# A change to a kernel

A Trainium2 kernel in Tile for eight cores. Each change is traced through the code before it is run; then its result is given, and at the end why.

## The inputs

From the reference program:

~~~python
kernel_name = 'mk_adaln_d1_jaxref_r8_9987db'
~~~

The reference program's inputs, by name, type and shape, before any split over the cores:

~~~text
L0_attn_x: bfloat16 [2, 1024, 128]
L0_attn_w_down_q: bfloat16 [64, 128]
L0_attn_w_down_kv: bfloat16 [64, 128]
L0_attn_w_up_q: bfloat16 [1024, 64]
L0_attn_w_up_k: bfloat16 [1024, 64]
L0_attn_w_up_v: bfloat16 [1024, 64]
L0_attn_w_out: bfloat16 [128, 1024]
L0_attn_ln_scale: bfloat16 [128]
L0_attn_ln_bias: bfloat16 [128]
L0_ffn_gate_w: bfloat16 [128, 8]
L0_ffn_gate_b: bfloat16 [8]
L0_ffn_w1: bfloat16 [8, 128, 512]
L0_ffn_b1: bfloat16 [8, 512]
L0_ffn_w2: bfloat16 [8, 512, 128]
L0_ffn_b2: bfloat16 [8, 128]
L0_c: bfloat16 [2, 128]
L0_wmod: bfloat16 [128, 768]
~~~

## The kernel

This version passes the check below.

~~~python
import numpy as np
import concourse.bass as bass
from concourse import mybir
F32 = mybir.dt.float32
BF = mybir.dt.bfloat16
H16 = mybir.dt.float16
AF = mybir.ActivationFunctionType
OP = mybir.AluOpType
AX = mybir.AxisListType
ALPHA = 0.42
C0 = 30.0
def input_shard_spec():
    return {
        "L0_attn_x": ("core_a", ("core_b", "hbm"), None),
        "L0_c": ("core_a", None),
        "L0_attn_w_up_q": ("hbm", None),
        "L0_attn_w_up_k": ("hbm", None),
        "L0_attn_w_up_v": ("hbm", None),
        "L0_attn_w_out": (None, "hbm"),
    }
def _rope_table():
    inv = 1.0 / 10000.0 ** (np.arange(0, 64, 2, dtype=np.float32) / 64)
    fr = np.outer(np.arange(1024, dtype=np.float32), inv)
    cos = np.concatenate([np.cos(fr), np.cos(fr)], -1)[:, ::2]
    sin = np.concatenate([np.sin(fr), np.sin(fr)], -1)[:, ::2]
    tab = np.zeros((4, 128, 512), np.float16)
    for b in range(4):
        col = np.arange(256)
        tok = 256 * b + 2 * (col % 128) + col // 128
        for p in range(128):
            d = p % 64
            tab[b, p, :256] = cos[tok, d // 2]
            tab[b, p, 256:] = sin[tok, d // 2] * (1.0 if d % 2 else -1.0)
    return tab.reshape(512, 512)
def _consts():
    c = np.zeros((128, 128 + 128 + 32), np.float16)
    c[:, :128] = np.eye(128)
    perm = np.zeros((128, 128))
    for i in range(128):
        perm[i, i ^ 1] = 1
    c[:, 128:256] = perm
    for p in range(128):
        for i in range(4):
            c[p, 256 + i * 8 + 2 * i + p // 64] = 1
    return c
def kernel(tc, ins, outs):
    nc = tc.nc
    out = outs[0]
    tab_d = nc.inline_tensor(_rope_table(), name="rope_tab")
    con_d = nc.inline_tensor(_consts(), name="con_tab")
    groups = [list(range(8))]
    from contextlib import ExitStack
    with ExitStack() as es:
        P = es.enter_context(tc.sbuf_pool(name="persist", bufs=1))
        W = es.enter_context(tc.sbuf_pool(name="work", bufs=3))
        PB = es.enter_context(tc.sbuf_pool(name="pbuf", bufs=4))
        ps = es.enter_context(tc.psum_pool(name="ps", bufs=2))
        po = es.enter_context(tc.psum_pool(name="po", bufs=2))
        pm = es.enter_context(tc.psum_pool(name="pm", bufs=2))
        def T(shape, dt, name):
            return P.tile(shape, dt, name=name)
        X = T([128, 2, 128], BF, "X")
        ccol = T([128, 1], BF, "ccol")
        wmod = T([128, 768], BF, "wmod")
        wd = T([128, 128], BF, "wd")
        con = T([128, 288], H16, "con")
        lnsb = T([128, 2], BF, "lnsb")
        wqk = T([128, 4, 128], BF, "wqk")
        nc.sync.dma_start(out=X[:], in_=ins["L0_attn_x"][:, :, :].rearrange("b (p t) d -> p (b t) d", p=128))
        nc.scalar.dma_start(out=ccol[:], in_=ins["L0_c"][:, :].rearrange("o d -> d o"))
        nc.gpsimd.dma_start(out=wd[0:64, :], in_=ins["L0_attn_w_down_q"][:, :])
        nc.sync.dma_start(out=con[:], in_=con_d[:, :])
        nc.gpsimd.dma_start(out=wd[64:128, :], in_=ins["L0_attn_w_down_kv"][:, :])
        nc.scalar.dma_start(out=wmod[:], in_=ins["L0_wmod"][:, :])
        nc.sync.dma_start(out=wqk[:, :, 0:64], in_=ins["L0_attn_w_up_q"][:, :].rearrange("(n p) c -> p n c", p=128))
        nc.gpsimd.dma_start(out=lnsb[:, 0:1], in_=ins["L0_attn_ln_scale"][:].unsqueeze(1))
        nc.gpsimd.dma_start(out=lnsb[:, 1:2], in_=ins["L0_attn_ln_bias"][:].unsqueeze(1))
        nc.sync.dma_start(out=wqk[:, :, 64:128], in_=ins["L0_attn_w_up_k"][:, :].rearrange("(n p) c -> p n c", p=128))
        nc.scalar.preload_act_table_set("natural_log_exp_and_others")
        pid = nc.partition_id()
        r4 = pid % 4
        blocks = [r4, 3 - (r4 + 2) % 4, (r4 + 2) % 4, 3 - r4]
        slots = [nc.s_assert_within(pid - r4 + b, 0, 7) for b in blocks]
        px = slots[1]
        CS = T([128, 4, 512], H16, "CS")
        for i in range(4):
            nc.sync.dma_start(out=CS[:, i, :], in_=tab_d[bass.ds(blocks[i] * 128, 128), :])
        wv = T([128, 4, 64], BF, "wv")
        wo = T([128, 512], BF, "wo")
        ET = mybir.EngineType
        es.enter_context(tc.manual_schedule(engines={ET.PE, ET.Activation, ET.DVE, ET.Pool}))
        QK = T([128, 8, 1536], H16, "QK")
        CK = T([128, 8, 66], H16, "CK")
        dum = T([128, 512], H16, "dum")
        nc.vector.memset(dum[:], 0.0)
        nc.gpsimd.memset(QK[64:128, :, 256:512], 8.0 * C0 / 63.0)
        nc.gpsimd.memset(CK[:], 1.0)
        nc.gpsimd.memset(QK[64:128, :, 512:768], -1.0)
        nc.vector.memset(QK[64:128, :, 0:256], -1.0)
        eps = T([128, 1], F32, "eps")
        nc.vector.memset(eps[:], 1e-5)
        tiny = T([128, 1], F32, "tiny")
        nc.vector.memset(tiny[:], 1e-18)
        lna = T([128, 1], F32, "lna")
        nc.vector.memset(lna[:], float(np.log(ALPHA / np.sqrt(128.0))))
        idh = con[:, 0:128]
        idb = T([128, 128], BF, "idb")
        pmb = T([128, 128], BF, "pmb")
        sel = T([128, 4, 8], BF, "sel")
        dps = po.tile([128, 512], F32, name="o")
        def warm(n, dst):
            for _ in range(n):
                nc.tensor.matmul(dst, dum[:, 0:128], dum[:], start=True, stop=True)
        warm(8, dps[:])
        def stats(src, nm):
            st = P.tile([128, 2, 6], F32, name=nm + "s")
            mv = P.tile([128, 2, 2], F32, name=nm + "v")
            rs = P.tile([128, 2], F32, name=nm + "r")
            for t in range(2):
                nc.vector.bn_stats(st[:, t, :], src[:, t, :])
            for t in range(2):
                nc.vector.bn_aggr(mv[:, t, :], st[:, t, :])
            nc.scalar.activation(rs[:], mv[:, :, 1], AF.Ln, bias=eps[:])
            nc.scalar.activation(rs[:], rs[:], AF.Exp, scale=-0.5)
            return mv, rs
        sl = T([128, 4], F32, "sl")
        nc.scalar.activation(sl[:, 0:1], ccol[:], AF.Exp, scale=-1.0)
        mv, rs = stats(X, "l1")
        nc.vector.tensor_scalar(sl[:, 1:2], sl[:, 0:1], 1.0, None, OP.add)
        nc.vector.reciprocal(sl[:, 2:3], sl[:, 1:2])
        sbc = T([128, 128], H16, "sbc")
        nc.vector.tensor_scalar(sbc[:], ccol[:].broadcast_to([128, 128]), sl[:, 2:3], None, OP.mult)
        mps = ps.tile([128, 1024], F32, name="s")
        nc.tensor.matmul(mps[:, 0:512], sbc[:], wmod[:, 0:512], start=True, stop=True)
        nc.tensor.matmul(mps[:, 512:768], sbc[:], wmod[:, 512:768], start=True, stop=True)
        warm(2, dps[:])
        MOD = T([128, 6, 128], F32, "MOD")
        a1h = T([128, 128], H16, "a1h")
        sah = T([128, 128], H16, "sah")
        H = T([128, 2, 128], H16, "H")
        z = T([128, 2, 128], H16, "z")
        nc.scalar.activation(a1h[:], mps[:, 128:256], AF.Identity, bias=1.0)
        nc.scalar.copy(sah[:], mps[:, 0:128])
        nc.vector.tensor_copy(idb[:], con[:, 0:128])
        for t in range(2):
            nc.vector.tensor_scalar(z[:, t, :], X[:, t, :], mv[:, t, 0:1], rs[:, t:t + 1], OP.subtract, OP.mult)
        nc.vector.tensor_copy(pmb[:], con[:, 128:256])
        nc.vector.tensor_tensor(z[:], z[:], a1h[:].unsqueeze(1).broadcast_to([128, 2, 128]), OP.mult)
        nc.vector.tensor_tensor(H[:], z[:], sah[:].unsqueeze(1).broadcast_to([128, 2, 128]), OP.add)
        wdp = pm.tile([128, 512], F32, name="m")
        wdpb = wdp[:].bitcast(BF)
        nc.tensor.transpose(wdpb[:, 0:128], wd[:], idb[:])
        wdT = T([128, 128], H16, "wdT")
        nc.scalar.copy(wdT[:], wdpb[:, 0:128])
        lns32 = T([128, 1], F32, "lns32")
        nc.scalar.copy(lns32[:], lnsb[:, 0:1])
        wdTs = T([128, 128], H16, "wdTs")
        nc.scalar.activation(wdTs[:], wdpb[:, 0:128], AF.Copy, scale=lns32[:])
        cbp = pm.tile([128, 512], F32, name="m")
        nc.tensor.matmul(cbp[:, 0:1], wdT[:], lnsb[:, 1:2], start=True, stop=True)
        cbias = T([128, 1], F32, "cbias")
        nc.scalar.copy(cbias[:], cbp[:, 0:1])
        WT = []
        wps = []
        for idm in (idb, pmb):
            pp = pm.tile([128, 512], F32, name="m")
            pb = pp[:].bitcast(BF)
            for i in range(4):
                nc.tensor.transpose(pb[:, i * 128:(i + 1) * 128], wqk[:, i, :], idm[:])
            wps.append(pb)
        WQ, WK, WQs, WKs = (T([128, 512], H16, n) for n in ("WQ", "WK", "WQs", "WKs"))
        nc.gpsimd.memset(WK[0:64, :], 0.0)
        nc.gpsimd.memset(WQ[64:128, :], 0.0)
        nc.gpsimd.memset(WKs[0:64, :], 0.0)
        nc.gpsimd.memset(WQs[64:128, :], 0.0)
        nc.scalar.copy(WK[64:128, :], wps[0][64:128, 0:512])
        warm(6, dps[:])
        mv, rs = stats(H, "l2")
        nc.vector.tensor_copy(sel[:].rearrange("p a b -> p (a b)"), con[:, 256:288])
        n2 = T([128, 2, 128], H16, "n2")
        nc.scalar.copy(WQ[0:64, :], wps[0][0:64, 0:512])
        nc.scalar.copy(WKs[64:128, :], wps[1][64:128, 0:512])
        nc.scalar.copy(WQs[0:64, :], wps[1][0:64, 0:512])
        nc.scalar.copy(MOD[:, 2:6].rearrange("p a b -> p (a b)"), mps[:, 256:768])
        pp = pm.tile([128, 512], F32, name="m")
        pb = pp[:].bitcast(H16)
        for t in range(2):
            nc.vector.tensor_scalar(n2[:, t, :], H[:, t, :], mv[:, t, 0:1], rs[:, t:t + 1], OP.subtract, OP.mult)
            nc.tensor.transpose(pb[:, t * 128:(t + 1) * 128], n2[:, t, :], idh)
        warm(2, dps[:])
        hT = T([128, 256], H16, "hT")
        nc.vector.tensor_copy(hT[:], pb[:, 0:256])
        cT = T([128, 4, 256], H16, "cT")
        pp = pm.tile([128, 512], F32, name="m")
        nc.tensor.matmul(pp[:, 0:256], wdTs[:], hT[:], start=True, stop=True)
        warm(2, dps[:])
        nc.vector.tensor_scalar(cT[:, 0, :], pp[:, 0:256], cbias[:], None, OP.add)
        every = T([128, 8, 256], H16, "every")
        with tc.collective(replica_groups=groups, shared_outs=[every[:]], sems=1) as cc:
            (recv,) = cc.sems
            cc.remote_dma_broadcast_einops(every[:], cT[:, 0, :], remote_sem=recv, repeat="R p f -> S p R f")
            cc.wait_inc(recv, 16, acquire=[every[:]])
        nc.gpsimd.memset(QK[64:128, :, 1024:1536], -1.0)
        nc.gpsimd.memset(QK[64:128, :, 768:1024], 8.0 * C0 / 63.0)
        def ckblock(bs):
            pp = pm.tile([128, 512], F32, name="m")
            pb = pp[:].bitcast(H16)
            n = 2 * len(bs)
            for j in range(n):
                nc.tensor.transpose(pb[:, j * 64:(j + 1) * 64], cT[64:128, bs[j // 2], (j % 2) * 128:(j % 2) * 128 + 128], idh[64:128, 64:128])
            nc.vector.tensor_copy(CK[:, 2 * bs[0]:2 * bs[0] + n, 0:64], pb[:, 0:64 * n].rearrange("p (a b) -> p a b", a=n))
        TT = {}
        def half(i, b, j):
            ws = slice(128 * i, 128 * i + 128)
            if j == 0:
                TT[i, b] = W.tile([128, 2, 512], H16, name="t")
            isq, bb = (j == 1, b) if b < 2 else (False, 2 + j)
            pa = pm.tile([128, 512], F32, name="m")
            for k, w in enumerate((WQ, WQs) if isq else (WK, WKs)):
                nc.tensor.matmul(pa[:, k * 256:(k + 1) * 256], w[:, ws], cT[:, bb, :], start=True, stop=True)
            nc.vector.tensor_tensor(TT[i, b][:, j, :], pa[:], CS[:, bb, :], OP.mult)
        def adds(i, b, pool_add=True):
            t = TT[i, b]
            for hh in (1, 0):
                rr = slice(64 * hh, 64 * hh + 64)
                eng = nc.gpsimd if hh == 1 and pool_add else nc.vector
                eng.tensor_tensor(QK[0:64, 2 * i + hh, 512 * b:512 * b + 512].rearrange("p (a c) -> p a c", a=2), t[rr, :, 0:256], t[rr, :, 256:512], OP.add)
        def half_add(i, b, pool_add=True):
            half(i, b, 1)
            adds(i, b, pool_add)
        def unit(i, b, pool_add=True):
            half(i, b, 0)
            half_add(i, b, pool_add)
        def norm_up(b, W0, w, n):
            sq = W.tile([128, 1024], BF, name="sq")
            for g in range(n):
                pp = ps.tile([128, 1024], F32, name="s")
                m = 4 // n
                for k in range(m):
                    i = m * g + k
                    nc.tensor.matmul(pp[:, k * w:(k + 1) * w], W0[:, 128 * i:128 * i + 128], cT[:, b, 0:w], start=True, stop=True)
                nc.scalar.activation(sq[:, g * m * w:(g + 1) * m * w], pp[:, 0:m * w], AF.Square)
            return sq
        def norm_sel(sq, dst, w):
            for i in range(4):
                nc.tensor.matmul(dst, sel[:, i, :], sq[:, i * w:(i + 1) * w], start=(i == 0), stop=(i == 3), skip_group_check=True)
        kss = T([8, 1], F32, "kss")
        def mrow(b, src):
            lr = W.tile([8, 256], F32, name="lr")
            nc.scalar.activation(lr[:], src, AF.Ln, bias=tiny[0:8], scale=kss[:])
            mr = W.tile([8, 256], H16, name="mr")
            nc.scalar.activation(mr[:], lr[:], AF.Exp, scale=0.5, bias=lna[0:8])
            nc.sync.dma_start(out=QK[64:65, :, 512 * b + 256:512 * b + 512], in_=mr[:])
        nk = po.tile([128, 512], F32, name="o")
        nq = po.tile([128, 512], F32, name="o")
        sk = norm_up(0, WK, 128, 1)
        sq = norm_up(0, WQ, 256, 2)
        half(0, 0, 0)
        half(0, 0, 1)
        norm_sel(sk, nk[0:8, 0:128], 128)
        nc.vector.tensor_reduce(kss[:], nk[0:8, 0:128], AX.X, OP.add)
        norm_sel(sq, nq[0:8, 0:256], 256)
        mrow(0, nq[0:8, 0:256])
        adds(0, 0, False)
        def gathered(j):
            nc.vector.tensor_copy(cT[:, j, :], every[:, bass.ds(slots[j], 1), :].rearrange("p o f -> p (o f)"))
        WVO = T([128, 4, 136], H16, "WVO")
        woT = T([128, 4, 136], H16, "woT")
        def wo_t():
            pp = pm.tile([128, 512], F32, name="m")
            pb = pp[:].bitcast(BF)
            for i in range(4):
                nc.tensor.transpose(pb[:, i * 128:(i + 1) * 128], wo[:, i * 128:(i + 1) * 128], idb[:])
            nc.vector.tensor_copy(woT[:, :, 0:128], pb[:, 0:512].rearrange("p (a b) -> p a b", a=4))
        def wo_g():
            pp = pm.tile([128, 512], F32, name="m")
            for i in range(4):
                nc.tensor.matmul(pp[:, i * 8:(i + 1) * 8], wo[:, i * 128:(i + 1) * 128], gag[:], start=True, stop=True)
            nc.vector.tensor_copy(woT[:, :, 128:136], pp[:, 0:32].rearrange("p (a b) -> p a b", a=4))
        def wvo(g, hh):
            rr = slice(hh * 64, hh * 64 + 64)
            pp = pm.tile([128, 512], F32, name="m")
            for k in range(2):
                i = 2 * g + k
                nc.tensor.matmul(pp[rr, k * 136:(k + 1) * 136], wv[rr, i, :], woT[rr, i, :], start=True, stop=True)
            pv3 = pp[rr, 0:272].rearrange("p (a b) -> p a b", a=2)
            nc.vector.tensor_tensor(WVO[rr, 2 * g:2 * g + 2, 0:128], pv3[:, :, 0:128], G["ga"][rr].unsqueeze(1).broadcast_to([64, 2, 128]), OP.mult)
            nc.vector.tensor_copy(WVO[rr, 2 * g:2 * g + 2, 128:136], pv3[:, :, 128:136])
        gw = T([128, 8], BF, "gw")
        gbt = T([128, 8], BF, "gbt")
        w1 = T([128, 8, 512], BF, "w1")
        w2 = T([128, 8, 512], BF, "w2")
        b1n = T([8, 512], BF, "b1n")
        b2 = T([8, 128], BF, "b2")
        def moe_loads():
            nc.gpsimd.tensor_copy(gw[0:1, 0:1], every[0:1, 0, 0:1])
            nc.gpsimd.tensor_copy(gbt[0:1, 0:1], every[0:1, 0, 0:1])
            nc.gpsimd.tensor_copy(b1n[0:1, 0:1], every[0:1, 0, 0:1])
            nc.gpsimd.tensor_copy(b2[0:1, 0:1], every[0:1, 0, 0:1])
            for t in (w1, w2):
                nc.gpsimd.tensor_copy(t[0:1, :, 0:1].rearrange("p e o -> p (e o)"), every[0:1, 0, 0:8])
            nc.sync.dma_start(out=wv[:], in_=ins["L0_attn_w_up_v"][:, :].rearrange("(n p) c -> p n c", p=128))
            nc.sync.dma_start(out=wo[:], in_=ins["L0_attn_w_out"][:, :])
            nc.sync.dma_start(out=gw[:], in_=ins["L0_ffn_gate_w"][:, :])
            nc.sync.dma_start(out=gbt[:], in_=ins["L0_ffn_gate_b"][:].partition_broadcast(128))
            nc.sync.dma_start(out=b1n[:], in_=ins["L0_ffn_b1"][:, :])
            nc.sync.dma_start(out=b2[:], in_=ins["L0_ffn_b2"][:, :])
            for e in range(0, 8, 2):
                nc.sync.dma_start(out=w1[:, e:e + 2, :], in_=ins["L0_ffn_w1"][e:e + 2, :, :].rearrange("e d h -> d e h"))
                nc.sync.dma_start(out=w2[:, e:e + 2, :], in_=ins["L0_ffn_w2"][e:e + 2, :, :].rearrange("e (p c) d -> p e (c d)", p=128))
        cb1 = T([128, 128], F32, "cb1")
        G = {}
        id32 = T([128, 128], F32, "id32")
        b1f = T([128, 8, 4], F32, "b1f")
        io = T([128, 8], F32, "io")
        def late_consts():
            for j, nm in ((2, "ga"), (5, "gb")):
                g = T([128, 128], F32, nm)
                s = T([128, 128], F32, nm + "s")
                G[nm] = g
                nc.gpsimd.tensor_scalar(s[:], MOD[:, j], 0.0, None, OP.is_ge)
                nc.gpsimd.tensor_scalar(s[:], s[:], 2.0, -1.0, OP.mult, OP.add)
                nc.gpsimd.tensor_tensor(g[:], MOD[:, j], s[:], OP.mult)
                nc.gpsimd.tensor_scalar(g[:], g[:], 0.25, None, OP.max)
                nc.gpsimd.tensor_tensor(g[:], g[:], s[:], OP.mult)
            nc.gpsimd.tensor_scalar(cb1[:], MOD[:, 4], 1.0, None, OP.add)
            nc.gpsimd.tensor_copy(id32[:], con[:, 0:128])
            nc.gpsimd.iota(io[:], pattern=[[1, 8]], base=1, channel_multiplier=0, allow_small_or_imprecise_dtypes=True)
            nc.gpsimd.tensor_tensor(gH[:], H[:], G["ga"][:].unsqueeze(1).broadcast_to([128, 2, 128]), OP.mult)
            nc.gpsimd.tensor_tensor(gH[:], gH[:], X[:], OP.add)
        def late_consts2():
            for e in range(8):
                nc.gpsimd.tensor_tensor(w2g[:, e, :].rearrange("p (c d) -> p c d", c=4), w2[:, e, :].rearrange("p (c d) -> p c d", c=4), G["gb"][:].unsqueeze(1).broadcast_to([128, 4, 128]), OP.mult)
            nc.gpsimd.tensor_tensor(b2g[:], b2[:], G["gb"][0:8, :], OP.mult)
        gH = T([128, 2, 128], F32, "gH")
        w2g = T([128, 8, 512], H16, "w2g")
        b2g = T([8, 128], H16, "b2g")
        one = T([128, 128], F32, "one")
        nc.gpsimd.memset(one[:], 1.0)
        gwc = T([128, 8], F32, "gwc")
        gag = T([128, 8], H16, "gag")
        csum = T([128, 8], F32, "csum")
        lcon = T([128, 8], F32, "lcon")
        sbb = T([128, 128], F32, "sbb")
        gw32 = T([128, 8], F32, "gw32")
        def gate_cols():
            pp = pm.tile([128, 512], F32, name="m")
            for k, j in enumerate((2, 3, 4)):
                nc.tensor.matmul(pp[:, k:k + 1], wmod[:, j * 128:(j + 1) * 128], sbc[:, 0:1], start=True, stop=True)
            col = T([128, 4], F32, "col")
            nc.vector.tensor_copy(col[:, 0:3], pp[:, 0:3])
            nc.vector.tensor_scalar(col[:, 3:4], col[:, 0:1], 0.0, None, OP.is_ge)
            nc.vector.tensor_scalar(col[:, 3:4], col[:, 3:4], 2.0, -1.0, OP.mult, OP.add)
            nc.vector.tensor_tensor(col[:, 0:1], col[:, 0:1], col[:, 3:4], OP.mult)
            nc.vector.scalar_tensor_tensor(col[:, 0:1], col[:, 0:1], 0.25, col[:, 3:4], OP.max, OP.mult)
            nc.vector.tensor_scalar(col[:, 2:3], col[:, 2:3], 1.0, None, OP.add)
            nc.vector.tensor_scalar(gwc[:], gw[:], col[:, 2:3], None, OP.mult)
            nc.vector.tensor_scalar(gag[:], gwc[:], col[:, 0:1], None, OP.mult)
            nc.vector.tensor_copy(sbb[:], col[:, 1:2].broadcast_to([128, 128]))
            nc.vector.tensor_copy(gw32[:], gw[:])
        def gate_sums():
            pp = pm.tile([128, 512], F32, name="m")
            nc.tensor.matmul(pp[:, 0:8], one[:], gwc[:], start=True, stop=True)
            nc.tensor.matmul(pp[:, 8:16], sbb[:], gw32[:], start=True, stop=True)
            nc.vector.tensor_copy(csum[:], pp[:, 0:8])
            nc.vector.tensor_tensor(lcon[:], pp[:, 8:16], gbt[:], OP.add)
        def b1_cols():
            pp = pm.tile([128, 512], F32, name="m")
            pb = pp[:].bitcast(BF)
            for k in range(4):
                nc.tensor.transpose(pb[:, k * 8:(k + 1) * 8], b1n[:, k:512:4], idb[0:8, 0:8])
            nc.vector.tensor_copy(b1f[:], pb[:, 0:32].rearrange("p (k e) -> p e k", k=4))
        RI = T([128, 2, 4, 4], F32, "RI")
        OT = T([128, 2, 4, 256], H16, "OT")
        mine = T([128, 256], H16, "mine")
        every2 = T([128, 8, 256], H16, "every2")
        koff = [0, 128, 512, 640, 1024, 1152, 1280, 1408]
        KT = {"A": [(0, 0), (0, 1), (1, 0), (1, 1)], "B": [(0, 2), (0, 3), (1, 2), (1, 3)],
              "C": [(0, 4), (0, 5), (0, 6), (0, 7)], "D": [(1, 4), (1, 5), (1, 6), (1, 7)]}
        steps = []
        for hq, i in ((0, 0), (1, 0), (0, 1), (1, 1), (1, 2), (1, 3), (0, 2), (0, 3)):
            steps += [(hq, i, c) for c in "ABCD"]
        PT = {}
        SP = {}
        OA = {}
        def score(n):
            half, i, c = steps[n]
            sp = ps.tile([128, 1024], F32, name="s")
            q = 512 * half + 256
            for j, (hh, kt) in enumerate(KT[c]):
                h = 2 * i + hh
                nc.tensor.matmul(sp[:, j * 256:(j + 1) * 256], QK[:, h, koff[kt]:koff[kt] + 128], QK[:, h, q:q + 256], start=True, stop=True)
            pt = PB.tile([128, 1024], BF, name="pt")
            nc.scalar.activation(pt[:], sp[:], AF.Exp, scale=0.125)
            PT[steps[n]] = pt
        def pvs(half, i, c):
            if c == "A":
                OA[half, i] = po.tile([128, 512], F32, name="o")
            oa = OA[half, i]
            pt = PT[half, i, c]
            for j, (hh, kt) in enumerate(KT[c]):
                for t in range(2):
                    g = 2 * t + hh
                    nc.tensor.matmul(oa[:, g * 65:(g + 1) * 65], pt[:, j * 256 + t * 128:j * 256 + t * 128 + 128], CK[:, kt, 0:65], start=(c == "A" and j == 0 and t == 0), stop=(kt == 7), skip_group_check=True)
        ON = {}
        def pv(n):
            half, i, c = steps[n]
            pvs(half, i, c)
            if c == "D":
                ov = OA[half, i][:, 0:260].rearrange("p (g c) -> p g c", g=4)
                nc.vector.reciprocal(RI[:, half, i, :], ov[:, :, 64])
                on = W.tile([128, 256], H16, name="on")
                nc.vector.tensor_tensor(on[:].rearrange("p (g c) -> p g c", g=4), ov[:, :, 0:64], RI[:, half, i, :].unsqueeze(2).broadcast_to([128, 4, 64]), OP.mult)
                ON[half, i] = on
        def otrans(half, i):
            pp = pm.tile([128, 512], F32, name="m")
            pb = pp[:].bitcast(H16)
            for t in range(2):
                nc.tensor.transpose(pb[:, t * 128:(t + 1) * 128], ON[half, i][:, t * 128:(t + 1) * 128], idh)
            nc.vector.tensor_copy(OT[:, half, i, :], pb[:, 0:256])
        ACC = {}
        def proj(half, iss):
            if iss[0] == 0:
                ACC[half] = pm.tile([128, 512], F32, name="m") if half == 1 else po.tile([128, 512], F32, name="o")
            for i in iss:
                for t in range(2):
                    w = 136 if half == 0 else 128
                    nc.tensor.matmul(ACC[half][:, t * w:(t + 1) * w], OT[:, half, i, t * 128:(t + 1) * 128], WVO[:, i, 0:w], start=(i == 0 and t == 0), stop=(i == 3), skip_group_check=True)
        def send():
            nc.vector.tensor_copy(mine[:], ACC[1][:, 0:256])
            with tc.collective(replica_groups=groups, shared_outs=[every2[:]], sems=1) as cc:
                (recv,) = cc.sems
                cc.remote_dma_broadcast_einops(every2[:], mine[:], remote_sem=recv, repeat="R p f -> S p R f")
                cc.wait_inc(recv, 16, acquire=[every2[:]])
        pre = T([128, 2, 128], F32, "pre")
        preT = T([128, 256], F32, "preT")
        preL = T([128, 2, 8], F32, "preL")
        def residual():
            nc.vector.tensor_tensor(pre[:].rearrange("p t d -> p (t d)"), gH[:].rearrange("p t d -> p (t d)"), every2[:, bass.ds(px, 1), :].rearrange("p o f -> p (o f)"), OP.add)
        def residual_t():
            pp = pm.tile([128, 512], F32, name="m")
            for t in range(2):
                nc.tensor.transpose(pp[:, t * 128:(t + 1) * 128], pre[:, t, :], id32[:])
            nc.scalar.copy(preT[:], pp[:, 0:256])
        def residual_l():
            pp = ps.tile([128, 1024], F32, name="s")
            for t in range(2):
                nc.tensor.matmul(pp[:, t * 8:(t + 1) * 8], preT[:, t * 128:(t + 1) * 128], gwc[:], start=True, stop=True)
            nc.scalar.copy(preL[:].rearrange("p t e -> p (t e)"), pp[:, 0:16])
        ix = {s: n for n, s in enumerate(steps)}
        fill = {}
        def at(n, f, *a):
            fill.setdefault(n, []).append((f, a))
        hu = [(i, b, j) for i in (1, 2, 3) for b in range(3) for j in range(2)]
        for n, (i, b, j) in enumerate(hu):
            at(n, (half, half_add)[j], i, b, *((j,) if j == 0 else (n > 1,)))
        at(4, moe_loads)
        at(18, gate_cols)
        at(19, wo_t)
        at(20, late_consts2)
        at(28, gate_sums)
        for hf_ in range(2):
            for i in range(4):
                if (hf_, i) != (0, 3):
                    at(ix[hf_, i, "D"] + 2, otrans, hf_, i)
        at(21, wo_g)
        for k in range(4):
            at(22 + k, wvo, k // 2, k % 2)
        e = ix[1, 3, "D"] + 4
        at(e, proj, 1, [0, 1, 2, 3])
        at(e, send)
        at(ix[0, 2, "D"] + 3, proj, 0, [0, 1, 2])
        at(ix[0, 2, "D"] + 3, b1_cols)
        N = len(steps)
        at(N - 1, residual)
        for j in (1, 2, 3):
            gathered(j)
        warm(1, nk[:])
        half(0, 1, 0)
        half(0, 1, 1)
        warm(1, nq[:])
        sp = norm_up(1, WQ, 256, 2)
        adds(0, 1, False)
        half(0, 2, 0)
        half(0, 2, 1)
        adds(0, 2, False)
        warm(1, nq[:])
        score(0)
        norm_sel(sp, nk[0:8, 0:256], 256)
        mrow(1, nk[0:8, 0:256])
        score(1)
        ckblock([0, 1, 2, 3])
        late_consts()
        for n in range(N):
            if n + 2 < N:
                score(n + 2)
            pv(n)
            for f, a in fill.get(n, []):
                f(*a)
        otrans(0, 3)
        residual_t()
        proj(0, [3])
        residual_l()
        acc = ACC[0]
        dps = ps.tile([128, 1024], F32, name="s")
        warm(10, dps[:, 0:512])
        a3 = acc[:, 0:272].rearrange("p (t d) -> p t d", t=2)
        x2 = T([128, 2, 128], F32, "x2")
        nc.vector.tensor_tensor(x2[:], a3[:, :, 0:128], pre[:], OP.add)
        mv, rs = stats(x2, "l3")
        raw = T([128, 2, 8], F32, "raw")
        nc.vector.tensor_tensor(raw[:], a3[:, :, 128:136], preL[:], OP.add)
        nmr = T([128, 2], F32, "nmr")
        L = T([128, 2, 8], F32, "L")
        for t in range(2):
            nc.vector.scalar_tensor_tensor(raw[:, t, :], csum[:], mv[:, t, 0:1], raw[:, t, :], OP.mult, OP.subtract)
        nc.vector.scalar_tensor_tensor(nmr[:], mv[:, :, 0], -1.0, rs[:], OP.mult, OP.mult)
        nrs = T([128, 2], F32, "nrs")
        nc.vector.tensor_scalar(nrs[:], rs[:], -1.0, None, OP.mult)
        for t in range(2):
            nc.vector.scalar_tensor_tensor(L[:, t, :], raw[:, t, :], nrs[:, t:t + 1], lcon[:], OP.mult, OP.add)
        hf = T([128, 2, 128], H16, "hf")
        srt = T([128, 2, 8], F32, "srt")
        for t in range(2):
            nc.vector.max(srt[:, t, :], L[:, t, :])
        nv = T([128, 2], F32, "nv")
        nc.vector.tensor_scalar(nv[:], srt[:, :, 0], -1.0, None, OP.mult)
        E = T([128, 2, 8], F32, "E")
        sm = T([128, 2], F32, "sm")
        c = T([128, 2, 8], F32, "c")
        for t in range(2):
            nc.scalar.activation(hf[:, t, :], x2[:, t, :], AF.Identity, scale=rs[:, t:t + 1], bias=nmr[:, t:t + 1])
            nc.gpsimd.tensor_tensor(hf[:, t, :], hf[:, t, :], cb1[:], OP.mult)
            nc.gpsimd.tensor_tensor(hf[:, t, :], hf[:, t, :], MOD[:, 3], OP.add)
        for t in range(2):
            nc.scalar.activation(E[:, t, :], L[:, t, :], AF.Exp, bias=nv[:, t:t + 1], accum_out=sm[:, t:t + 1])
            nc.vector.scalar_tensor_tensor(c[:, t, :], L[:, t, :], srt[:, t, 1:2], io[:], OP.is_ge, OP.mult)
        nc.vector.scalar_tensor_tensor(c[:], E[:], 0.0, c[:], OP.is_gt, OP.mult)
        rm = T([128, 2], F32, "rm")
        nc.vector.tensor_reduce(rm[:], c[:], AX.X, OP.max)
        oh = T([128, 2, 8], F32, "oh")
        ws = T([128, 2], F32, "ws")
        we = T([128, 2, 8], F32, "we")
        nc.vector.reciprocal(sm[:], sm[:])
        for t in range(2):
            nc.vector.scalar_tensor_tensor(we[:, t, :], io[:], rm[:, t:t + 1], E[:, t, :], OP.is_equal, OP.mult, accum_out=ws[:, t:t + 1])
        xs = T([128, 2, 128], H16, "xs")
        for t in range(2):
            nc.vector.tensor_scalar(xs[:, t, :], hf[:, t, :], ws[:, t:t + 1], sm[:, t:t + 1], OP.mult, OP.mult)
        tp = pm.tile([128, 512], F32, name="m")
        tpb = tp[:].bitcast(H16)
        for t in range(2):
            nc.tensor.transpose(tpb[:, t * 128:(t + 1) * 128], xs[:, t, :], idh)
        xsT = T([128, 256], H16, "xsT")
        nc.vector.tensor_copy(xsT[:], tpb[:, 0:256])
        ohs = T([128, 2, 8], BF, "ohs")
        for t in range(2):
            nc.vector.tensor_scalar(oh[:, t, :], io[:], rm[:, t:t + 1], None, OP.is_equal)
        nc.vector.tensor_copy(ohs[:], oh[:])
        tq = pm.tile([128, 512], F32, name="m")
        tpc = tq[:].bitcast(BF)
        for t in range(2):
            nc.tensor.transpose(tpc[0:8, t * 128:(t + 1) * 128], ohs[:, t, :], idb[:])
        mT = T([8, 256], BF, "mT")
        nc.scalar.copy(mT[:], tpc[0:8, 0:256])
        ya = T([128, 2, 128], F32, "ya")
        hds = []
        def up(e):
            hd = []
            for g in range(2):
                hp = pm.tile([128, 512], F32, name="m") if g == 0 else ps.tile([128, 1024], F32, name="s")
                h = PB.tile([128, 512], BF, name=f"hd{g}")
                for k in range(2):
                    kk = 2 * g + k
                    nc.tensor.matmul(hp[:, k * 256:(k + 1) * 256], w1[:, e, kk:512:4], xsT[:], start=True, stop=True)
                for k in range(2):
                    kk = 2 * g + k
                    cs = slice(k * 256, k * 256 + 256)
                    if g == 0 or e % 3 == 1:
                        nc.scalar.activation(h[:, cs], hp[:, cs], AF.Relu, bias=b1f[:, e, kk:kk + 1])
                    else:
                        nc.vector.tensor_scalar(h[:, cs], hp[:, cs], b1f[:, e, kk:kk + 1], 0.0, OP.add, OP.max)
                hd.append(h)
            hds.append(hd)
        fin = T([128, 256], BF, "fin")
        def down(e):
            hd = hds[e]
            yp = po.tile([128, 512], F32, name="o")
            for t in range(2):
                for k in range(4):
                    nc.tensor.matmul(yp[:, t * 128:(t + 1) * 128], hd[k // 2][:, (k % 2) * 256 + t * 128:(k % 2) * 256 + t * 128 + 128], w2g[:, e, k * 128:(k + 1) * 128], start=(k == 0), stop=(k == 3))
            for t in range(2):
                dst = fin[:, t * 128:(t + 1) * 128] if e == 7 else ya[:, t, :]
                nc.vector.scalar_tensor_tensor(dst, yp[:, t * 128:(t + 1) * 128], oh[:, t, e:e + 1], ya[:, t, :], OP.mult, OP.add)
        up(0)
        yb = pm.tile([128, 512], F32, name="m")
        for t in range(2):
            nc.tensor.matmul(yb[:, t * 128:(t + 1) * 128], mT[:, t * 128:(t + 1) * 128], b2g[:], start=True, stop=True)
        nc.vector.tensor_tensor(ya[:], yb[:, 0:256].rearrange("p (t d) -> p t d", t=2), x2[:], OP.add)
        up(1)
        for e in range(8):
            if e < 6:
                up(e + 2)
            down(e)
        allf = T([128, 8, 256], BF, "allf")
        with tc.collective(replica_groups=groups, shared_outs=[allf[:]], sems=1) as cc:
            (recv,) = cc.sems
            cc.remote_dma_broadcast_einops(allf[:], fin[:], remote_sem=recv, repeat="R p f -> S p R f")
            cc.wait_inc(recv, 16, acquire=[allf[:]])
        nc.sync.dma_start(out=out[:, :, :].rearrange("b s d -> (b s) d").rearrange("(r p t) d -> p r (t d)", r=8, p=128), in_=allf[:])
~~~

## The check

Each version is built for the chip and then run in the instruction-level simulator with its race detector on. The run must end, and the outputs must be finite and agree with the reference within bounds. A version can fail by a data race, a semaphore race, a deadlock, NaN or inf, wrong values, a read of memory that it has not written, or a refusal by the build. The simulator fills memory that was never written with NaN and refuses most reads of bytes that still belong to an earlier tile. Tile gives a tile its slot at its first write; tiles of one tag take their slots in the order in which the code first writes them, while other ready work may be reordered; a deadlock over slots is found when the kernel is built.

## Change 1, to the kernel above

~~~diff
--- before.py
+++ after.py
@@ -7,8 +7,10 @@
 AF = mybir.ActivationFunctionType
 OP = mybir.AluOpType
 AX = mybir.AxisListType
-ALPHA = 0.42
-C0 = 30.0
+ALPHA = 0.45
+C0 = 20.0
+R_LO = float(np.exp(-80.0))
+R_HI = float(np.exp(70.0))
 def input_shard_spec():
     return {
         "L0_attn_x": ("core_a", ("core_b", "hbm"), None),
@@ -46,6 +48,7 @@
 def kernel(tc, ins, outs):
     nc = tc.nc
     out = outs[0]
+    I32 = mybir.dt.int32
     tab_d = nc.inline_tensor(_rope_table(), name="rope_tab")
     con_d = nc.inline_tensor(_consts(), name="con_tab")
     groups = [list(range(8))]
@@ -432,6 +435,53 @@
                 (recv,) = cc.sems
                 cc.remote_dma_broadcast_einops(every2[:], mine[:], remote_sem=recv, repeat="R p f -> S p R f")
                 cc.wait_inc(recv, 16, acquire=[every2[:]])
+        cnt = T([128, 2], F32, "cnt")
+        fi = T([1, 2], I32, "fi")
+        def count(half):
+            r = RI[:, half].rearrange("p i g -> p (i g)")
+            a = W.tile([128, 16], F32, name="fa")
+            b = W.tile([128, 16], F32, name="fb")
+            nc.vector.tensor_scalar(a[:], r, R_LO, None, OP.is_lt)
+            nc.vector.scalar_tensor_tensor(b[:], r, R_HI, a[:], OP.is_gt, OP.add, accum_out=cnt[:, half:half + 1])
+        def total(half):
+            pp = pm.tile([128, 512], F32, name="m")
+            nc.tensor.matmul(pp[0:1, 0:1], cnt[:, half:half + 1], one[:, 0:1], start=True, stop=True)
+            nc.vector.tensor_copy(fi[0:1, half:half + 1], pp[0:1, 0:1])
+        def flag(half):
+            return nc.values_load(fi[0:1, half:half + 1], engines=(ET.PE, ET.Activation, ET.DVE), min_val=0, max_val=4096)
+        def exact(half):
+            for i in range(4):
+                on = W.tile([128, 256], H16, name="on")
+                for hh in range(2):
+                    h = 2 * i + hh
+                    for t in range(2):
+                        sp = ps.tile([128, 1024], F32, name="s")
+                        q = 512 * half + 256 + 128 * t
+                        for o, k, w in ((0, 0, 256), (256, 512, 256), (512, 1024, 512)):
+                            nc.tensor.matmul(sp[:, o:o + w], QK[0:64, h, q:q + 128], QK[0:64, h, k:k + w], start=True, stop=True)
+                        mx = W.tile([128, 2], F32, name="mx")
+                        nc.vector.tensor_reduce(mx[:, 0:1], sp[:], AX.X, OP.max)
+                        nc.vector.tensor_scalar(mx[:, 1:2], mx[:, 0:1], -0.125, None, OP.mult)
+                        pt = PB.tile([128, 1024], BF, name="pt")
+                        nc.scalar.activation(pt[:], sp[:], AF.Exp, scale=0.125, bias=mx[:, 1:2])
+                        pp = pm.tile([128, 512], F32, name="m")
+                        pb = pp[:].bitcast(BF)
+                        for kt in range(8):
+                            nc.tensor.transpose(pb[:, kt * 128:(kt + 1) * 128], pt[:, kt * 128:(kt + 1) * 128], idb[:])
+                        pq = PB.tile([128, 1024], BF, name="pt")
+                        nc.vector.tensor_copy(pq[:], pb[:, 0:1024])
+                        oa = po.tile([128, 512], F32, name="o")
+                        for kt in range(8):
+                            nc.tensor.matmul(oa[:, 0:65], pq[:, kt * 128:(kt + 1) * 128], CK[:, kt, 0:65], start=(kt == 0), stop=(kt == 7))
+                        ri = W.tile([128, 1], F32, name="ri")
+                        nc.vector.reciprocal(ri[:], oa[:, 64:65])
+                        g = 2 * t + hh
+                        nc.vector.tensor_scalar(on[:, g * 64:(g + 1) * 64], oa[:, 0:64], ri[:], None, OP.mult)
+                ON[half, i] = on
+                otrans(half, i)
+        def guard():
+            with tc.If(flag(1) > 0, preferred_fallthrough_block=False):
+                exact(1)
         pre = T([128, 2, 128], F32, "pre")
         preT = T([128, 256], F32, "preT")
         preL = T([128, 2, 8], F32, "preL")
@@ -467,6 +517,9 @@
         for k in range(4):
             at(22 + k, wvo, k // 2, k % 2)
         e = ix[1, 3, "D"] + 4
+        at(e - 3, count, 1)
+        at(e - 2, total, 1)
+        at(e, guard)
         at(e, proj, 1, [0, 1, 2, 3])
         at(e, send)
         at(ix[0, 2, "D"] + 3, proj, 0, [0, 1, 2])
@@ -497,111 +550,120 @@
             pv(n)
             for f, a in fill.get(n, []):
                 f(*a)
+        fin = T([128, 256], BF, "fin")
+        def tail(acc, sfx):
+            residual_l()
+            dps = ps.tile([128, 1024], F32, name="s")
+            if not sfx:
+                warm(10, dps[:, 0:512])
+            a3 = acc[:, 0:272].rearrange("p (t d) -> p t d", t=2)
+            x2 = T([128, 2, 128], F32, "x2" + sfx)
+            nc.vector.tensor_tensor(x2[:], a3[:, :, 0:128], pre[:], OP.add)
+            mv, rs = stats(x2, "l3" + sfx)
+            raw = T([128, 2, 8], F32, "raw" + sfx)
+            nc.vector.tensor_tensor(raw[:], a3[:, :, 128:136], preL[:], OP.add)
+            nmr = T([128, 2], F32, "nmr" + sfx)
+            L = T([128, 2, 8], F32, "L" + sfx)
+            for t in range(2):
+                nc.vector.scalar_tensor_tensor(raw[:, t, :], csum[:], mv[:, t, 0:1], raw[:, t, :], OP.mult, OP.subtract)
+            nc.vector.scalar_tensor_tensor(nmr[:], mv[:, :, 0], -1.0, rs[:], OP.mult, OP.mult)
+            nrs = T([128, 2], F32, "nrs" + sfx)
+            nc.vector.tensor_scalar(nrs[:], rs[:], -1.0, None, OP.mult)
+            for t in range(2):
+                nc.vector.scalar_tensor_tensor(L[:, t, :], raw[:, t, :], nrs[:, t:t + 1], lcon[:], OP.mult, OP.add)
+            hf = T([128, 2, 128], H16, "hf" + sfx)
+            srt = T([128, 2, 8], F32, "srt" + sfx)
+            for t in range(2):
+                nc.vector.max(srt[:, t, :], L[:, t, :])
+            nv = T([128, 2], F32, "nv" + sfx)
+            nc.vector.tensor_scalar(nv[:], srt[:, :, 0], -1.0, None, OP.mult)
+            E = T([128, 2, 8], F32, "E" + sfx)
+            sm = T([128, 2], F32, "sm" + sfx)
+            c = T([128, 2, 8], F32, "c" + sfx)
+            for t in range(2):
+                nc.scalar.activation(hf[:, t, :], x2[:, t, :], AF.Identity, scale=rs[:, t:t + 1], bias=nmr[:, t:t + 1])
+                nc.gpsimd.tensor_tensor(hf[:, t, :], hf[:, t, :], cb1[:], OP.mult)
+                nc.gpsimd.tensor_tensor(hf[:, t, :], hf[:, t, :], MOD[:, 3], OP.add)
+            for t in range(2):
+                nc.scalar.activation(E[:, t, :], L[:, t, :], AF.Exp, bias=nv[:, t:t + 1], accum_out=sm[:, t:t + 1])
+                nc.vector.scalar_tensor_tensor(c[:, t, :], L[:, t, :], srt[:, t, 1:2], io[:], OP.is_ge, OP.mult)
+            nc.vector.scalar_tensor_tensor(c[:], E[:], 0.0, c[:], OP.is_gt, OP.mult)
+            rm = T([128, 2], F32, "rm" + sfx)
+            nc.vector.tensor_reduce(rm[:], c[:], AX.X, OP.max)
+            oh = T([128, 2, 8], F32, "oh" + sfx)
+            ws = T([128, 2], F32, "ws" + sfx)
+            we = T([128, 2, 8], F32, "we" + sfx)
+            nc.vector.reciprocal(sm[:], sm[:])
+            for t in range(2):
+                nc.vector.scalar_tensor_tensor(we[:, t, :], io[:], rm[:, t:t + 1], E[:, t, :], OP.is_equal, OP.mult, accum_out=ws[:, t:t + 1])
+            xs = T([128, 2, 128], H16, "xs" + sfx)
+            for t in range(2):
+                nc.vector.tensor_scalar(xs[:, t, :], hf[:, t, :], ws[:, t:t + 1], sm[:, t:t + 1], OP.mult, OP.mult)
+            tp = pm.tile([128, 512], F32, name="m")
+            tpb = tp[:].bitcast(H16)
+            for t in range(2):
+                nc.tensor.transpose(tpb[:, t * 128:(t + 1) * 128], xs[:, t, :], idh)
+            xsT = T([128, 256], H16, "xsT" + sfx)
+            nc.vector.tensor_copy(xsT[:], tpb[:, 0:256])
+            ohs = T([128, 2, 8], BF, "ohs" + sfx)
+            for t in range(2):
+                nc.vector.tensor_scalar(oh[:, t, :], io[:], rm[:, t:t + 1], None, OP.is_equal)
+            nc.vector.tensor_copy(ohs[:], oh[:])
+            tq = pm.tile([128, 512], F32, name="m")
+            tpc = tq[:].bitcast(BF)
+            for t in range(2):
+                nc.tensor.transpose(tpc[0:8, t * 128:(t + 1) * 128], ohs[:, t, :], idb[:])
+            mT = T([8, 256], BF, "mT" + sfx)
+            nc.scalar.copy(mT[:], tpc[0:8, 0:256])
+            ya = T([128, 2, 128], F32, "ya" + sfx)
+            if not sfx:
+                count(0)
+                total(0)
+            hds = []
+            def up(e):
+                hd = []
+                for g in range(2):
+                    hp = pm.tile([128, 512], F32, name="m") if g == 0 else ps.tile([128, 1024], F32, name="s")
+                    h = PB.tile([128, 512], BF, name=f"hd{g}")
+                    for k in range(2):
+                        kk = 2 * g + k
+                        nc.tensor.matmul(hp[:, k * 256:(k + 1) * 256], w1[:, e, kk:512:4], xsT[:], start=True, stop=True)
+                    for k in range(2):
+                        kk = 2 * g + k
+                        cs = slice(k * 256, k * 256 + 256)
+                        if g == 0 or e % 3 == 1:
+                            nc.scalar.activation(h[:, cs], hp[:, cs], AF.Relu, bias=b1f[:, e, kk:kk + 1])
+                        else:
+                            nc.vector.tensor_scalar(h[:, cs], hp[:, cs], b1f[:, e, kk:kk + 1], 0.0, OP.add, OP.max)
+                    hd.append(h)
+                hds.append(hd)
+            def down(e):
+                hd = hds[e]
+                yp = po.tile([128, 512], F32, name="o")
+                for t in range(2):
+                    for k in range(4):
+                        nc.tensor.matmul(yp[:, t * 128:(t + 1) * 128], hd[k // 2][:, (k % 2) * 256 + t * 128:(k % 2) * 256 + t * 128 + 128], w2g[:, e, k * 128:(k + 1) * 128], start=(k == 0), stop=(k == 3))
+                for t in range(2):
+                    dst = fin[:, t * 128:(t + 1) * 128] if e == 7 else ya[:, t, :]
+                    nc.vector.scalar_tensor_tensor(dst, yp[:, t * 128:(t + 1) * 128], oh[:, t, e:e + 1], ya[:, t, :], OP.mult, OP.add)
+            up(0)
+            yb = pm.tile([128, 512], F32, name="m")
+            for t in range(2):
+                nc.tensor.matmul(yb[:, t * 128:(t + 1) * 128], mT[:, t * 128:(t + 1) * 128], b2g[:], start=True, stop=True)
+            nc.vector.tensor_tensor(ya[:], yb[:, 0:256].rearrange("p (t d) -> p t d", t=2), x2[:], OP.add)
+            up(1)
+            for e in range(8):
+                if e < 6:
+                    up(e + 2)
+                down(e)
         otrans(0, 3)
         residual_t()
         proj(0, [3])
-        residual_l()
-        acc = ACC[0]
-        dps = ps.tile([128, 1024], F32, name="s")
-        warm(10, dps[:, 0:512])
-        a3 = acc[:, 0:272].rearrange("p (t d) -> p t d", t=2)
-        x2 = T([128, 2, 128], F32, "x2")
-        nc.vector.tensor_tensor(x2[:], a3[:, :, 0:128], pre[:], OP.add)
-        mv, rs = stats(x2, "l3")
-        raw = T([128, 2, 8], F32, "raw")
-        nc.vector.tensor_tensor(raw[:], a3[:, :, 128:136], preL[:], OP.add)
-        nmr = T([128, 2], F32, "nmr")
-        L = T([128, 2, 8], F32, "L")
-        for t in range(2):
-            nc.vector.scalar_tensor_tensor(raw[:, t, :], csum[:], mv[:, t, 0:1], raw[:, t, :], OP.mult, OP.subtract)
-        nc.vector.scalar_tensor_tensor(nmr[:], mv[:, :, 0], -1.0, rs[:], OP.mult, OP.mult)
-        nrs = T([128, 2], F32, "nrs")
-        nc.vector.tensor_scalar(nrs[:], rs[:], -1.0, None, OP.mult)
-        for t in range(2):
-            nc.vector.scalar_tensor_tensor(L[:, t, :], raw[:, t, :], nrs[:, t:t + 1], lcon[:], OP.mult, OP.add)
-        hf = T([128, 2, 128], H16, "hf")
-        srt = T([128, 2, 8], F32, "srt")
-        for t in range(2):
-            nc.vector.max(srt[:, t, :], L[:, t, :])
-        nv = T([128, 2], F32, "nv")
-        nc.vector.tensor_scalar(nv[:], srt[:, :, 0], -1.0, None, OP.mult)
-        E = T([128, 2, 8], F32, "E")
-        sm = T([128, 2], F32, "sm")
-        c = T([128, 2, 8], F32, "c")
-        for t in range(2):
-            nc.scalar.activation(hf[:, t, :], x2[:, t, :], AF.Identity, scale=rs[:, t:t + 1], bias=nmr[:, t:t + 1])
-            nc.gpsimd.tensor_tensor(hf[:, t, :], hf[:, t, :], cb1[:], OP.mult)
-            nc.gpsimd.tensor_tensor(hf[:, t, :], hf[:, t, :], MOD[:, 3], OP.add)
-        for t in range(2):
-            nc.scalar.activation(E[:, t, :], L[:, t, :], AF.Exp, bias=nv[:, t:t + 1], accum_out=sm[:, t:t + 1])
-            nc.vector.scalar_tensor_tensor(c[:, t, :], L[:, t, :], srt[:, t, 1:2], io[:], OP.is_ge, OP.mult)
-        nc.vector.scalar_tensor_tensor(c[:], E[:], 0.0, c[:], OP.is_gt, OP.mult)
-        rm = T([128, 2], F32, "rm")
-        nc.vector.tensor_reduce(rm[:], c[:], AX.X, OP.max)
-        oh = T([128, 2, 8], F32, "oh")
-        ws = T([128, 2], F32, "ws")
-        we = T([128, 2, 8], F32, "we")
-        nc.vector.reciprocal(sm[:], sm[:])
-        for t in range(2):
-            nc.vector.scalar_tensor_tensor(we[:, t, :], io[:], rm[:, t:t + 1], E[:, t, :], OP.is_equal, OP.mult, accum_out=ws[:, t:t + 1])
-        xs = T([128, 2, 128], H16, "xs")
-        for t in range(2):
-            nc.vector.tensor_scalar(xs[:, t, :], hf[:, t, :], ws[:, t:t + 1], sm[:, t:t + 1], OP.mult, OP.mult)
-        tp = pm.tile([128, 512], F32, name="m")
-        tpb = tp[:].bitcast(H16)
-        for t in range(2):
-            nc.tensor.transpose(tpb[:, t * 128:(t + 1) * 128], xs[:, t, :], idh)
-        xsT = T([128, 256], H16, "xsT")
-        nc.vector.tensor_copy(xsT[:], tpb[:, 0:256])
-        ohs = T([128, 2, 8], BF, "ohs")
-        for t in range(2):
-            nc.vector.tensor_scalar(oh[:, t, :], io[:], rm[:, t:t + 1], None, OP.is_equal)
-        nc.vector.tensor_copy(ohs[:], oh[:])
-        tq = pm.tile([128, 512], F32, name="m")
-        tpc = tq[:].bitcast(BF)
-        for t in range(2):
-            nc.tensor.transpose(tpc[0:8, t * 128:(t + 1) * 128], ohs[:, t, :], idb[:])
-        mT = T([8, 256], BF, "mT")
-        nc.scalar.copy(mT[:], tpc[0:8, 0:256])
-        ya = T([128, 2, 128], F32, "ya")
-        hds = []
-        def up(e):
-            hd = []
-            for g in range(2):
-                hp = pm.tile([128, 512], F32, name="m") if g == 0 else ps.tile([128, 1024], F32, name="s")
-                h = PB.tile([128, 512], BF, name=f"hd{g}")
-                for k in range(2):
-                    kk = 2 * g + k
-                    nc.tensor.matmul(hp[:, k * 256:(k + 1) * 256], w1[:, e, kk:512:4], xsT[:], start=True, stop=True)
-                for k in range(2):
-                    kk = 2 * g + k
-                    cs = slice(k * 256, k * 256 + 256)
-                    if g == 0 or e % 3 == 1:
-                        nc.scalar.activation(h[:, cs], hp[:, cs], AF.Relu, bias=b1f[:, e, kk:kk + 1])
-                    else:
-                        nc.vector.tensor_scalar(h[:, cs], hp[:, cs], b1f[:, e, kk:kk + 1], 0.0, OP.add, OP.max)
-                hd.append(h)
-            hds.append(hd)
-        fin = T([128, 256], BF, "fin")
-        def down(e):
-            hd = hds[e]
-            yp = po.tile([128, 512], F32, name="o")
-            for t in range(2):
-                for k in range(4):
-                    nc.tensor.matmul(yp[:, t * 128:(t + 1) * 128], hd[k // 2][:, (k % 2) * 256 + t * 128:(k % 2) * 256 + t * 128 + 128], w2g[:, e, k * 128:(k + 1) * 128], start=(k == 0), stop=(k == 3))
-            for t in range(2):
-                dst = fin[:, t * 128:(t + 1) * 128] if e == 7 else ya[:, t, :]
-                nc.vector.scalar_tensor_tensor(dst, yp[:, t * 128:(t + 1) * 128], oh[:, t, e:e + 1], ya[:, t, :], OP.mult, OP.add)
-        up(0)
-        yb = pm.tile([128, 512], F32, name="m")
-        for t in range(2):
-            nc.tensor.matmul(yb[:, t * 128:(t + 1) * 128], mT[:, t * 128:(t + 1) * 128], b2g[:], start=True, stop=True)
-        nc.vector.tensor_tensor(ya[:], yb[:, 0:256].rearrange("p (t d) -> p t d", t=2), x2[:], OP.add)
-        up(1)
-        for e in range(8):
-            if e < 6:
-                up(e + 2)
-            down(e)
+        tail(ACC[0], "")
+        with tc.If(flag(0) > 0, preferred_fallthrough_block=False):
+            exact(0)
+            proj(0, [0, 1, 2, 3])
+            tail(ACC[0], "x")
         allf = T([128, 8, 256], BF, "allf")
         with tc.collective(replica_groups=groups, shared_outs=[allf[:]], sems=1) as cc:
             (recv,) = cc.sems
~~~

### Trace

1. Hunks in order.
 - Constants: `ALPHA` 0.42→0.45, `C0` 30→20, new `R_LO`, `R_HI`. `ALPHA` and `C0` reach `lna` and two memsets of QK rows 64..127.
 - `I32` added.
 - New `cnt`, `fi`, `count`, `total`, `flag`, `exact`, `guard`. Tags: W `fa`, `fb`, `on`, `mx`, `ri`; PB `pt`; `ps` s; `pm` m; `po` o.
 - Schedule: `count` at e-3, `total` at e-2, `guard` at e before `proj`.
 - The end becomes `tail(acc, sfx)`, called once plainly and once inside `tc.If(flag(0) > 0, ...)` after `exact(0)` and a full `proj(0, ...)`.

2. Constants. The memset value becomes 8*20/63 = 2.54, over 63 rows of -1 partners, scaled by 0.125, so the exponent offset is -20. Row 64 is still overwritten by `mrow`. Softmax divides the offset out. P grows by about e^10 less the larger alpha term; bf16 holds that range, and PSUM sums are fp32. exp(-80)=1.8e-35 and exp(70)=2.5e30 are normal fp32. Values hold.

3. Is RI complete when counted? Order of (half,i): (0,0),(1,0),(0,1),(1,1),(1,2),(1,3),(0,2),(0,3). `ix[1,3,"D"]` is 23, so e=27. The last half-1 reciprocal is in `pv(23)`; `count(1)` runs in fill 24, `total(1)` in 25, `guard` in 27. `RI[:, half]` is [128,4,4], flattened to 16 columns, like `a` and `b`. `accum_out` writes `cnt[:, 1:2]`. For half 0, the last reciprocal is `pv(31)` and `count(0)` is in the tail. No unwritten read.

4. `total`: lhsT `cnt[:, half:half+1]` and rhs `one[:,0:1]` are both F32 [128,1], giving a [1,1] output at partition 0. `one` is memset before the loop. VectorE reads PSUM and writes an int32 SBUF cell; legal. The count is at most 128*16=2048, within `max_val=4096`.

5. `exact` shapes. The scores tile is two banks: pieces 0..255 and 256..511 in bank one, 512..1023 in bank two. Each matmul stays in one bank; disjoint columns with `start=True` clear only bits. Key columns 0, 512, 1024 match `koff`. Q starts at 512*half+256 (+128t): 768 and 896 for half 1. Eight bf16 transposes fill 1024*2 = 2048 bytes, exactly one bank. `pt`, `pq` and `idb` are BF. `g = 2*t+hh` agrees with `pvs`. Layout closes.

6. Slots at fill 27. `score(29)` has been issued, so `pt` of steps 28 and 29 are live across the branch, leaving two of four PB slots. One `exact` trip needs `pt` and `pq`: two. The last trip (i=3, hh=1, t=1) needs the same two, the former ones released by the transposes and the PV matmuls. `on`: ON[0,2] was written in `pv(27)` and is read by `otrans` at 29, leaving two of three; `exact` holds one, released by its own `otrans`. `po`: step 27 is (0,2,"D"), so its accumulator is read out already, and OA[0,3] begins at 28; both slots are usable. `pm`: ACC[1] is written only after `guard`. Slots come from a free pool rather than a fixed rotation, so no cycle over slots appears here.

7. Slots in the second branch. The first tail has read ACC[0] into x2 and raw; all hd and yp tiles are consumed. `proj(0, [0,1,2,3])` has `iss[0] == 0`, so it makes a new o tile. `down` cycles through the rest. `dps` in the "x" tail is never written, so it never gets a slot. `fin` is overwritten before the final collective, ordered by tile dependencies. Names with suffix x do not collide. Growth in bytes is a few KiB of persist; small.

8. Engines under the first condition. `flag` loads with `engines=(ET.PE, ET.Activation, ET.DVE)`. In `exact` the instructions are `nc.tensor.*`, `nc.vector.*` and `nc.scalar.activation`, and `otrans` uses tensor and vector only. The three engines that hold the value are exactly the ones that need to branch. The first `If` is consistent.

9. Engines under the second condition. Does its body stay on the same three? It calls `tail(ACC[0], "x")`, which contains
 `nc.gpsimd.tensor_tensor(hf[:, t, :], hf[:, t, :], cb1[:], OP.mult)`
 and the MOD add after it, two per t, four in all. These are explicit gpsimd instructions, and Pool is not in the tuple. Each engine has its own instruction stream and program counter, as the Trainium skill's architecture page states, so Pool cannot follow the branch of another engine; it needs the condition in a register of its own. `values_load` fills none on Pool. Pool instructions in the body therefore have no condition to branch on. Either the builder rejects an instruction whose engine is not covered by the condition, or Pool would run them regardless and wait on an ACT result that is never produced when the flag is 0. The former is met first, at build. The builder's handling of that mismatch is not printed.

10. Remaining places. The collectives stand outside both branches, so all cores take part. `residual_l` inside `tail` rewrites preL from preT, same values. `fi` cells are written by DVE before each `flag` load, under a tracked tile. `for e in range(8)` within `tail` is local and does not disturb the scheduled e.

11. Weighing. Numerics, shapes and slots close. The one unmatched pair is the three-engine flag around a body with Pool instructions. It exists on every schedule and does not depend on the data, because both branches are built whether taken or not. A build refusal is the likeliest first failure, a hang on Pool the next. If the builder supplies Pool's branch itself, the version would pass.

Verdict before the run: the build refuses it (chance of passing: 36 in 100).

### Result

The version deadlocked.

~~~text
concourse.bass_interp.DeadlockException: Deadlock detected!
Tile pt_1228 (needed by I-1219, BassTileConditionalBlock from kernel.py::483) is waiting for a slot of tag 'pt' (without tag= or offset=, a tile's tag is its name) of pool 'pbuf' (bufs=4); only 2 of that tag's slots are held (by pt_1179, pt_1194), but this control-flow block can't start until as many are free as its body uses.
If the tiles on a line above must be live at the same time, raise bufs= for their tag or give some of them another tag.
Core 0, ins I-1753, InstMatmult from kernel.py::431 deadlocked waiting for instruction I-1352, InstTensorCopy from kernel.py::423 to complete in instruction I-1753
Core 0, ins I-1753, InstMatmult from kernel.py::431 deadlocked waiting for instruction I-1219, BassTileConditionalBlock from kernel.py::483 to start in instruction I-1753
Core 0, ins I-1753, InstMatmult from kernel.py::431 deadlocked waiting for instruction I-1749, InstMatmult from kernel.py::422 to start in instruction I-1753
Core 0, ins I-1754, InstMatmult from kernel.py::431 deadlocked waiting for instruction I-1352, InstTensorCopy from kernel.py::423 to complete in instruction I-1754
Core 0, ins I-1754, InstMatmult from kernel.py::431 deadlocked waiting for instruction I-1753, InstMatmult from kernel.py::431 to start in instruction I-1754
Core 0, ins I-1754, InstMatmult from kernel.py::431 deadlocked waiting for instruction I-1749, InstMatmult from kernel.py::422 to start in instruction I-1754
Core 0, ins I-1755, InstMatmult from kernel.py::431 deadlocked waiting for instruction I-1754, InstMatmult from kernel.py::431 to start in instruction I-1755
Core 0, ins I-1755, InstMatmult from kernel.py::431 deadlocked waiting for instruction I-1753, In
~~~

## Trying a fix

The message says that block I-1219, line 483, needs `pt` slots while pt_1179 and pt_1194 hold two of four, and that it cannot start until its body's whole need is free. That is likely the `If` in `guard`. At n = 27 `score(28)` and `score(29)` have already written the tiles of steps 28 and 29; only `pv(28)` and `pv(29)`, behind `guard` in PE's fixed order, release them. The two `PB.tile(..., name="pt")` calls of `exact`, unrolled sixteen times, draw on the same tag, and the body evidently uses more than two. A repair must give the body slots that no tile live across it holds. Moving `guard` would not do, since `score` runs two steps ahead. Tag `on` has the same slip: `ON[0, 2]` stays live until step 29.

~~~diff
--- before.py
+++ after.py
@@ -452,5 +452,5 @@
         def exact(half):
             for i in range(4):
-                on = W.tile([128, 256], H16, name="on")
+                on = W.tile([128, 256], H16, name="onx")
                 for hh in range(2):
                     h = 2 * i + hh
@@ -463,5 +463,5 @@
                         nc.vector.tensor_reduce(mx[:, 0:1], sp[:], AX.X, OP.max)
                         nc.vector.tensor_scalar(mx[:, 1:2], mx[:, 0:1], -0.125, None, OP.mult)
-                        pt = PB.tile([128, 1024], BF, name="pt")
+                        pt = PB.tile([128, 1024], BF, name="ptx")
                         nc.scalar.activation(pt[:], sp[:], AF.Exp, scale=0.125, bias=mx[:, 1:2])
                         pp = pm.tile([128, 512], F32, name="m")
@@ -469,5 +469,5 @@
                         for kt in range(8):
                             nc.tensor.transpose(pb[:, kt * 128:(kt + 1) * 128], pt[:, kt * 128:(kt + 1) * 128], idb[:])
-                        pq = PB.tile([128, 1024], BF, name="pt")
+                        pq = PB.tile([128, 1024], BF, name="ptx")
                         nc.vector.tensor_copy(pq[:], pb[:, 0:1024])
                         oa = po.tile([128, 512], F32, name="o")
~~~

Only `exact` uses `ptx` and `onx`, so both are free when the first block starts. They add 4 * 2048 + 3 * 512 = 9728 bytes per partition, which SBUF should hold. The PSUM tags `s`, `m` and `o` have no tile live across `guard`. The main remaining risk is the second branch: its Pool instructions stand under a flag loaded on three engines only, and the build stopped before that was tested. The never-written `dps` is a smaller one. Chance of passing: 62 in 100.

The patched version was refused by the build.

~~~text
ValueError: tc.If if_I-2140: instruction I-4986 in arm block tile_context_88_test_kernel_if_I-2140_false executes on engine Pool, but the condition value is only available on Activation, DVE, PE — engines without the condition value skip the If's arms entirely, so this work would never execute and anything synchronizing with it would deadlock at the join. Make the condition value available on Pool (e.g. values_load(..., engines=...) or alloc_registers(..., engines=...) that include it), or move this work out of the If.
~~~

### A second try, on top of the first

The deadlock over `pt` is gone, and the mismatch that it hid now shows, as step 9 of the trace suspected. The refusal names if_I-2140 and an instruction I-4986 on Pool in one of its arms, while the condition exists on Activation, DVE and PE only. It is the `If` on `flag(0)`: its body calls `tail(ACC[0], "x")`, whose two `nc.gpsimd.tensor_tensor` lines on `hf`, unrolled over t, give four Pool instructions. The body of `guard` has none. `flag` loads the value with `engines=(ET.PE, ET.Activation, ET.DVE)`, so Pool would skip the arm and DVE, reading `hf` for `xs`, would wait for good. The repair must load the value on Pool too, for half 0; half 1 needs no fourth engine. Moving the `hf` work to another engine would change the plain tail as well.

~~~diff
--- before.py
+++ after.py
@@ -449,5 +449,5 @@
             nc.vector.tensor_copy(fi[0:1, half:half + 1], pp[0:1, 0:1])
         def flag(half):
-            return nc.values_load(fi[0:1, half:half + 1], engines=(ET.PE, ET.Activation, ET.DVE), min_val=0, max_val=4096)
+            return nc.values_load(fi[0:1, half:half + 1], engines=(ET.PE, ET.Activation, ET.DVE) + ((ET.Pool,) if half == 0 else ()), min_val=0, max_val=4096)
         def exact(half):
             for i in range(4):
~~~

Every engine of the second body now holds the condition: PE, Activation, DVE and Pool; no DMA is issued there. Pool reads the cell of `fi` that DVE wrote in `total(0)`, a tracked dependency, and meets no earlier work that waits on the branch. The first branch is unchanged. Scheduling has already got past both blocks. What remains untested is the simulated run itself: values under the new constants, the joins, and the race detector. Chance of passing: 77 in 100.

The patched version passed the check.

The pass confirms that the patched version builds and ends with right values, though it was not run on a chip. It cures both faults, keeps the whole change and costs 9728 bytes of SBUF per partition. The tag `onx` was never tested alone, and whether either branch was taken is not printed. "Scheduling has already got past both blocks" was not shown by the refusal; the pass shows it. "Moving `guard` would not do" is too strong: `score` has nothing left to issue after n = 29, and in fill 31, after `pv(31)`, no `pt` tile is live, so `guard`, `proj` and `send` could have moved there, ahead of `residual`, as far as that tag goes; no run tried it. Nor was loading the value on Pool the only repair: the refusal also allows moving the work out of the `If`, and `tail` takes `sfx`, so the `hf` lines of the second tail could use another engine without a change to the plain tail.

## Why change 1 failed

The first rule comes from the message: a control-flow block cannot start until as many slots of a tag are free as its body uses. Before the change no such block stood in the loop, so each `pt` tile could wait for the matmuls of `pv` that free it. The added branch stands between the writers and those readers. PE is in `manual_schedule`, and `proj`, queued ahead of `pv(28)`, waits for the `otrans` copy inside the block. How many slots the block takes is not printed. It is more than the two that were left, and at most four, since the patched body writes 32 `ptx` tiles on four slots and passes: the need does not exceed the tag's slots, however many tiles the body writes.

The second rule comes from the refusal: an engine without the condition value skips the arms of an `If`, so the value has to be available on each engine that has work there. Before the change the `hf` lines stood outside any branch and needed no condition.

On a chip. The build stops while the instructions are being ordered, so no program exists and nothing reaches a chip.

The trace in hindsight. Step 6 went wrong. It counted correctly, "leaving two of four PB slots", then set against it "One `exact` trip needs `pt` and `pq`: two". It assumed that slots recycle between trips as in straight code. A block under `tc.If` is scheduled as one unit, so its need has to be met before it starts. The close of step 6, "no cycle over slots appears here", is false, and step 11 repeats it in "Numerics, shapes and slots close". The last sentence of step 11 is false for the same reason: with Pool's branch supplied, the version would still have deadlocked over `pt`.

The same step passed tag `on` on a one-slot need, although `exact` writes four such tiles while ON[0,2] is held. The patched version renames that one too; no run shows whether it would have stopped the build.

Step 9 was right about the gpsimd lines in the second branch: the builder rejects them, and it does not supply the condition on Pool. That fault was real but came second, since the deadlock was met first, against the order in step 11. The alternative in step 9, that Pool "would run them regardless", is false: by the refusal's text Pool would skip the arms, and whatever waits for its work would deadlock.

To carry over. When a `tc.If` body writes tiles of a tag that a software pipeline around it also uses, count the slots held at the block's place and compare what is left with what the whole body uses, not one trip. A holder whose reader is queued behind the block cannot free its slot before the block starts. Then list the engines of the body, called functions included, and load the condition on each of them, or move that work out of the `If`.
